# A change to a kernel

A Trainium2 kernel in raw Bass. Each change is traced through the code before it is run; then its result is given, and at the end why.

## The inputs

From the reference program:

~~~python
kernel_name = 'mk_lm_tower_d4_tok_ids256_r4_b9722d'
~~~

The reference program's inputs, by name, type and shape:

~~~text
x: int32 [4, 512]
mask_BSS_b0_1: bool [4, 512, 512]
fside_BSS_rel_dist: float32 [4, 512, 512]
L0_tok_atom_embed: float32 [100, 64]
L0_tok_neighbor_embed: float32 [100, 64]
L0_tok_w_rd: float32 [64]
L0_tok_w1: float32 [128, 64]
L0_tok_b1: float32 [64]
L0_tok_gamma: float32 [64]
L0_tok_beta: float32 [64]
L0_tok_w2: float32 [64, 64]
L0_tok_b2: float32 [64]
L0_attn_Wks: float32 [8, 64, 32]
L0_attn_Wqs: float32 [8, 64, 32]
L0_attn_Wvs: float32 [8, 64, 64]
L0_attn_Wo: float32 [8, 64, 64]
L0_ffn_gate_w: float32 [64, 16]
L0_ffn_gate_b: float32 [16]
L0_ffn_w1: float32 [16, 64, 128]
L0_ffn_b1: float32 [16, 128]
L0_ffn_w2: float32 [16, 128, 64]
L0_ffn_b2: float32 [16, 64]
L0_ffn_gamma: float32 [64]
L0_ffn_beta: float32 [64]
L1_attn_Wq: float32 [64, 64]
L1_attn_Wk: float32 [64, 64]
L1_attn_Wv: float32 [64, 64]
L1_ffn_W_gat: float32 [64, 16]
L1_ffn_att_src: float32 [4, 4]
L1_ffn_att_dst: float32 [4, 4]
L1_ffn_b_gat: float32 [16]
L1_ffn_ln_gamma: float32 [16]
L1_ffn_ln_beta: float32 [16]
L1_ffn_W1: float32 [4, 64, 128]
L1_ffn_b1: float32 [4, 128]
L1_ffn_W2: float32 [4, 128, 64]
L1_ffn_b2: float32 [4, 64]
L1_ffn_edge_index: int32 [2, 262144]
L2_attn_W_qkv: float32 [192, 64]
L2_attn_b_qkv: float32 [192]
L2_attn_kln_w: float32 [16, 1, 4]
L2_attn_kln_b: float32 [16, 1, 4]
L2_attn_vln_w: float32 [16, 1, 4]
L2_attn_vln_b: float32 [16, 1, 4]
L2_attn_W_proj: float32 [64, 64]
L2_attn_b_proj: float32 [64]
L2_ffn_router_w: float32 [8, 64]
L2_ffn_w1: float32 [8, 64, 64]
L2_ffn_b1: float32 [8, 64]
L2_ffn_w2: float32 [8, 64, 64]
L2_ffn_b2: float32 [8, 64]
L3_attn_Q: float32 [8, 32, 64]
L3_attn_K: float32 [8, 32, 64]
L3_attn_VO: float32 [8, 64, 64]
L3_ffn_ln1_w: float32 [64]
L3_ffn_ln2_w: float32 [64]
L3_ffn_wq: float32 [64, 64]
L3_ffn_wk: float32 [32, 64]
L3_ffn_wv: float32 [32, 64]
L3_ffn_wo: float32 [64, 64]
L3_ffn_router_w: float32 [8, 64]
L3_ffn_w1: float32 [8, 170, 64]
L3_ffn_w2: float32 [8, 64, 170]
L3_ffn_w3: float32 [8, 170, 64]
~~~

## The kernel

This version passes the check below. Parts that the changes do not touch are left out, as marked.

~~~python
from contextlib import ExitStack, contextmanager, nullcontext
import numpy as np
import concourse.bass as bass
from concourse import mybir
F32 = mybir.dt.float32
BF16 = mybir.dt.bfloat16
I32 = mybir.dt.int32
F8 = mybir.dt.float8e5
U8 = mybir.dt.uint8
U32 = mybir.dt.uint32
ALU = mybir.AluOpType
ACT = mybir.ActivationFunctionType
AX = mybir.AxisListType
P = 128
B, S, D = 4, 512, 64
NT = B * S // P
TB = S // P
# ... lines 18 to 23 left out
class Signal:
    def __init__(self, ctx, nc, name):
        self.sem = ctx.enter_context(nc.semaphore(name))
        self.count = 0
# ... lines 28 to 39 left out
CONSTS = {"ident": 128, "twin": 64, "pick": 16, "drop": 64, "last": 1, "lower": 128, "causal": 128, "iota": 128, "col": 1, "heads": 64, "cos": 512, "sin": 512, "hi": 16, "bins": 32, "own": 32, "eps": 2}
def constants():
# ... lines 42 to 48 left out
    at["ident"][:] = np.eye(P)
# ... lines 50 to 76 left out
def _program(nc, T, out, ctx):
# ... lines 78 to 85 left out
    PS = ctx.enter_context(nc.psum_tensor("PS", [P, 8, 512], F32))
    PSh = PS[:].rearrange("p b n -> p (b n)").bitcast(BF16).rearrange("p (b n) -> p b n", b=8)
    @contextmanager
    def stage(pe=0, act=0, dve=0, pool=0, trips=1):
        per = lambda n: n if trips > 1 else 0
        marks = [(tensor_done, pe), (scalar_done, act), (vector_done, dve), (pool_done, pool)]
        with nc.Block() as block:
            made = []
            def tally(signal, n, i=0):
                t = Tally(signal, signal.count, per(n), i)
# ... lines 96 to 100 left out
        for s, n in marks:
            assert any(t.k for t, _ in made if t.s is s) == bool(n), s.sem
            for t, _ in made:
                assert t.s is not s or t.k in (0, n), (s.sem.name, t.k, n)
            s.count += n * trips
# ... lines 106 to 123 left out
    for group, a, end in ((last_weights, 0, KEYS), (late_weights, KEYS, KEYS + EDGE)):
        for n in group:
            rows, cols = T["w_" + n].shape
            W["w_" + n] = late[0:rows, a:a + cols]
# ... lines 128 to 134 left out
    ident = C["ident"]
    def flat(t):
        return t[:].rearrange("p a b -> p (a b)")
    def transposed(src, dst, width=D):
        with stage(pe=NT, act=4) as (block, tallies):
            @block.tensor
            def _(eng):
                pe, _, _, _ = tallies()
                for t in range(NT):
                    cols = slice((t % 4) * P, (t % 4 + 1) * P)
                    if width == 2 * D:
                        nc.tensor.matmul(PS[0:D, t // 4, cols], src[:, t, :], ident, start=True, stop=True)
                        nc.tensor.matmul(PS[D:2 * D, t // 4, cols], src[:, t, :], ident, start=True, stop=True, skip_group_check=True).then_inc(pe.up(), 1)
                    else:
                        nc.tensor.transpose(PS[0:width, t // 4, cols], src[:, t, :], ident).then_inc(pe.up(), 1)
            @block.scalar
            def _(eng):
                pe, act, _, _ = tallies()
                for c in range(4):
                    eng.wait_ge(tensor_done.sem, pe.at(4 * c + 4))
                    nc.scalar.copy(dst[:, c * 512:(c + 1) * 512], PS[0:width, c, :]).then_inc(act.up(), 1)
    def normalised(src, dst, eps=LN_EPS, center=True, gamma=None, beta=None, turned=None, act_fn=None, eps_out=None):
# ... lines 157 to 189 left out
        if turned is not None:
            transposed(dst, turned, turned.shape[0])
# ... lines 192 to 223 left out
    def part(at, shape, dt=F32, rows=P):
        words = int(np.prod(shape)) * (1 if dt == U8 else 4) // 4
        v = arena[0:rows, at:at + words]
# ... lines 227 to 269 left out
    def softmax_attention(nh, G, batch, project, vo_src, vo_of, values, dst, scale, ones=1.0, causal=False, rope=None):
# ... lines 271 to 295 left out
        bank = lambda u: 2 * (number[u] % 3)
        base = {x: x.count for x in (vo_turned, vo_ready, xo_ready, proj_done, roped, qk_ready, rows_done, max_done, split_done, max_turned, max_ready, cols_done,
# ... lines 298 to 314 left out
        with nc.Block() as block:
            @block.tensor
            def _(eng):
# ... lines 318 to 330 left out
                def rows(s):
# ... lines 332 to 397 left out
                for s in range(TB):
                    rows(s)
                maxima(0)
                if TB < U:
                    rows(TB)
                eng.wait_ge(vo_ready.sem, at(vo_ready, 2))
                eng.wait_ge(xo_ready.sem, at(xo_ready, 3))
                for s in range(U + 1):
# ... lines 406 to 416 left out
                    if s + ahead < U:
                        rows(s + ahead)
# ... lines 419 to 428 left out
            def _(eng):
                def qk(g):
# ... lines 431 to 434 left out
                    nc.scalar.copy(QT[:, g % 3, :], PS[:, a, :]).then_inc(qk_ready.sem, 1)
                    nc.scalar.copy(KT[:, g % 3, :], PS[:, a + 1, :]).then_inc(qk_ready.sem, 1)
                def maxima(g):
                    eng.wait_ge(max_turned.sem, at(max_turned, g))
                    nc.scalar.copy(MT[:, g % 2, :], PSh[:, bank(("T", g, 0)), 0:S]).then_inc(max_ready.sem, 1)
                def contexts(g):
                    for p in range(NPAIR):
                        eng.wait_ge(mixed.sem, at(mixed, g * NPAIR + p))
                        nc.scalar.copy(CT[:, p, :], PS[:, 6 + p, :]).then_inc(ctx_ready.sem, 1)
# ... lines 444 to 573 left out
        for signal, k in ((vo_turned, 1), (vo_ready, 3), (xo_ready, 4), (proj_done, G * PU), (roped, 2 * PU * G if rope else 0), (qk_ready, 2 * G), (rows_done, U * NPAIR),
# ... lines 575 to 577 left out
            signal.count += k
# ... lines 579 to 582 left out
    turned = Signal(ctx, nc, "keys_turned")
# ... lines 584 to 589 left out
    def linear_attention(G, batch, project, vo_src, vo_of, values, dst, eps):
# ... lines 591 to 608 left out
        bank = lambda u: 2 * (number[u] % 3)
        base = {x: x.count for x in (vo_turned, vo_ready, xo_ready, proj_done, elu_part, qk_ready, diag_done, masked, turned, keys_ready, state_done, state_ready,
# ... lines 611 to 625 left out
        with nc.Block() as block:
# ... lines 627 to 631 left out
            def _(eng):
# ... lines 633 to 656 left out
                def turn(g):
                    a = slot(("T", g, 0))
                    for c in range(TB - 1):
                        ins = nc.tensor.transpose(PS[:, a, chunk(c)], KT[:, g % 3, chunk(c)], ident)
                    ins.then_inc(turned.sem, 1)
# ... lines 662 to 720 left out
            def _(eng):
# ... lines 722 to 733 left out
                for g in range(G):
                    a = bank(("T", g, 0))
                    eng.wait_ge(turned.sem, at(turned, g))
                    nc.scalar.copy(KK[:], PS[:, a, 0:(TB - 1) * P].rearrange("p (c n) -> p c n", n=P)).then_inc(keys_ready.sem, 1)
                    eng.wait_ge(state_done.sem, at(state_done, g))
                    nc.scalar.copy(SS[:], PS[:, a + 1, 0:(TB - 1) * D].rearrange("p (c n) -> p c n", n=D)).then_inc(state_ready.sem, 1)
                    if g + 2 < G:
                        elu(g + 2)
                    for p in range(2):
                        eng.wait_ge(mixed.sem, at(mixed, 2 * g + p))
                        nc.scalar.copy(CT[:, p, :], PS[:, 6 + p, :]).then_inc(ctx_ready.sem, 1)
# ... lines 745 to 809 left out
        for signal, k in ((vo_turned, 1), (vo_ready, 3), (xo_ready, 2), (proj_done, G), (elu_part, 4 * G), (qk_ready, 2 * G), (diag_done, 2 * G), (masked, 2 * G), (turned, G),
                          (keys_ready, G), (state_done, G), (state_ready, G), (mixed, 2 * G), (ctx_ready, 2 * G), (heads_out, 2 * G), (norm_step, 4 * G),
                          (heads_normed, 2 * G), (heads_added, 4 * G - 4), (last_added, 4)):
            signal.count += k
    def weight_products(pairs, dst, split):
        with stage(pe=1, act=1) as (block, tallies):
# ... lines 816 to 822 left out
            def _(eng):
                pe, act, _, _ = tallies()
                eng.wait_ge(tensor_done.sem, pe.at(1))
                nc.scalar.copy(dst[:, 0:len(pairs) * D], PS[0:D, 0, 0:len(pairs) * D]).then_inc(act.up(), 1)
# ... lines 827 to 851 left out
    def experts(E, T, rows, w1, w2, act_fn, gate, base, dst, b1=None, w3=None, b2=None, store=False, aside=None, block=None, entered=None, between=None):
        tiles = [(b, i) for b in range(B) for i in range(T)]
        U = len(tiles)
        u0, g0, d0, t0 = up_done.count, gates_done.count, down_done.count, turned_done.count
        h0, m0, k0, c0, a0 = hidden_done.count, mixed_done.count, gated_done.count, out_copied.count, out_added.count
# ... lines 857 to 864 left out
        with nullcontext(block) as block:
# ... lines 866 to 879 left out
            def _(eng):
                def up(n):
# ... lines 882 to 887 left out
                    ins = nc.tensor.matmul(PS[0:rows, up_bank(n), :], w1(i)[r], XT2[r, b * S:(b + 1) * S], start=True, stop=True)
                    if w3:
                        ins = nc.tensor.matmul(PS[0:rows, w3_bank(n), :], w3(i)[r], XT2[r, b * S:(b + 1) * S], start=True, stop=True)
# ... lines 891 to 903 left out
                def down(n):
# ... lines 905 to 917 left out
                    nc.tensor.matmul(PS[half(i), out_bank(b), :], w2(i), HG[0:rows, n % 4, :],
# ... lines 919 to 940 left out
            def _(eng):
                for n in range(U + LAG):
                    if n == RU:
                        entered["gates_out"]()
                    if n < U:
# ... lines 946 to 953 left out
                        nc.scalar.activation(HA[0:rows, n % 3, :], PS[0:rows, up_bank(n), :], act_fn, bias=bias).then_inc(hidden_done.sem, 1)
                    if n >= 3 and n - 3 < U and tiles[n - 3][1] == T - 1:
                        b = tiles[n - 3][0]
                        eng.wait_ge(down_done.sem, d0 + (b + 1) * T)
                        if b >= 2:
                            eng.wait_ge(turned_done.sem, t0 + b - 1)
                        nc.scalar.copy(OT[:, b % 2, :], PS[:, out_bank(b), :]).then_inc(out_copied.sem, 1)
            @block.vector
            def _(eng):
                for n in range(U + LAG + 2):
                    if n < U:
                        eng.wait_ge(hidden_done.sem, h0 + n + 1)
                        if w3:
                            ha = HA[0:rows, n % 3, :]
                            if n >= 2:
                                eng.wait_ge(gated_done.sem, k0 + n - 1)
                            nc.vector.tensor_tensor(HM[0:rows, n % 2, :], ha, PS[0:rows, w3_bank(n), :], ALU.mult).then_inc(mixed_done.sem, 1)
                            eng.wait_ge(mixed_done.sem, m0 + n + 1)
                            ha = HM[0:rows, n % 2, :]
                        else:
                            ha = HA[0:rows, n % 3, :]
                        eng.wait_ge(gates_done.sem, g0 + n + 1)
                        if n >= 4:
                            eng.wait_ge(down_done.sem, d0 + n - 3)
                        nc.vector.tensor_tensor(HG[0:rows, n % 4, :], ha, PS[0:rows, gate_bank(n), :], ALU.mult).then_inc(gated_done.sem, 1)
# ... lines 979 to 982 left out
                    if LAG + 1 <= n < U + LAG + 1 and tiles[n - LAG - 1][1] == T - 1:
                        b = tiles[n - LAG - 1][0]
                        y = slice(b * TB, (b + 1) * TB)
                        eng.wait_ge(turned_done.sem, t0 + b + 1)
                        nc.vector.tensor_tensor(dst[:, y, :], PS[:, out_bank(b), 0:TB * D].rearrange("p (t d) -> p t d", d=D), base[:, y, :], ALU.add).then_inc(out_added.sem, 1)
                eng.wait_ge(out_added.sem, a0 + B)
        for signal, k in ((up_done, U), (gates_done, U), (down_done, U), (turned_done, B), (hidden_done, U), (mixed_done, U if w3 else 0),
                          (gated_done, U), (out_copied, B), (out_added, B)):
            signal.count += k
# ... lines 992 to 1039 left out
    def features(w, srcs_T, dst, scale=None, bias=None):
        rows = dst.shape[0]
        with stage(pe=4, act=4) as (block, tallies):
            @block.tensor
            def _(eng):
                pe, _, _, _ = tallies()
                for c in range(4):
                    terms = w(c) if callable(w) else [(w, srcs_T[:, c * S:(c + 1) * S])]
                    for j, (l, r) in enumerate(terms):
                        ins = nc.tensor.matmul(PS[0:rows, c, :], l, r, start=(j == 0), stop=(j == len(terms) - 1))
                    ins.then_inc(pe.up(), 1)
            @block.scalar
            def _(eng):
                pe, act, _, _ = tallies()
                for c in range(4):
                    eng.wait_ge(tensor_done.sem, pe.at(c + 1))
                    nc.scalar.activation(dst[:, c * S:(c + 1) * S], PS[0:rows, c, :], ACT.Identity,
# ... lines 1057 to 1061 left out
    ids = part(14336, [N], I32, rows=ATOMS)
# ... lines 1063 to 1067 left out
    MV = sb("MV", [D, 8 * D])
# ... lines 1069 to 1071 left out
    NF = XT
# ... lines 1073 to 1146 left out
    def opening():
        with nc.Block() as block:
# ... lines 1149 to 1161 left out
            def _(eng):
                v = nc.gpsimd
                eng.wait_ge(first_in.sem, 16 * (2 + len(FIRST)))
                v.tensor_copy(identh[:], ident).then_inc(made.sem, 1)
                v.tensor_scalar(notident[:], ident, -1.0, 1.0, ALU.mult, ALU.add).then_inc(made.sem, 1)
# ... lines 1167 to 1278 left out
            def _(eng):
# ... lines 1280 to 1307 left out
                def turn(t):
# ... lines 1309 to 1312 left out
                    ins = nc.tensor.transpose(PS[0:D, t // TB, (t % TB) * P:(t % TB + 1) * P], X[:, t, :], ident)
# ... lines 1314 to 1325 left out
                for c in range(4):
                    nc.tensor.matmul(PS[0:D, c, :], w("atom_embed"), OH[:, c * S:(c + 1) * S], start=True, stop=True).then_inc(embedded.sem, 1)
                for t in range(NT):
                    ins = nc.tensor.matmul(PS[:, 4 + t // 8, (t % 8) * D:(t % 8 + 1) * D], OH[:, t * P:(t + 1) * P], w("neighbor_embed"), start=True, stop=True)
                    if t % 8 == 7:
                        ins.then_inc(near_done.sem, 1)
                bin_chunk(0)
                for b in range(B):
                    for j in range(TB):
                        near_sum(b, j)
                    bin_chunk(1 + b)
                for t in range(8):
                    joint(t)
                bin_chunk(5)
                for t in range(8, NT):
                    joint(t)
                for k in range(6, 10):
                    bin_chunk(k)
                for c in range(2):
                    for t in range(8):
                        turn(8 * c + t)
                    bin_chunk(10 + c)
                for c in range(2):
                    for t in range(8):
                        token(8 * c + t)
                    bin_chunk(12 + c)
                for k in range(14, NCH):
                    bin_chunk(k)
            @block.scalar
            def _(eng):
                eng.dma_start(ids[:], T["ids"].partition_broadcast(ATOMS)).then_inc(first_in.sem, 16)
                for n in FIRST:
                    eng.dma_start(W[n][:], held(n)).then_inc(first_in.sem, 16)
                for c in range(4):
                    eng.wait_ge(embedded.sem, c + 1)
                    nc.scalar.copy(ET[:, c * S:(c + 1) * S], PS[0:D, c, :]).then_inc(embed_out.sem, 1)
                for c in range(2):
                    eng.wait_ge(near_done.sem, c + 1)
                    nc.scalar.copy(NB[:, c * 8:(c + 1) * 8, :], PS[:, 4 + c, :].rearrange("p (t n) -> p t n", n=D)).then_inc(near_out.sem, 1)
                eng.wait_ge(keyed.sem, 5)
                def bins_out(m):
                    eng.wait_ge(binned.sem, 2 * m + 2)
                    for e in range(4):
                        own = slice(32 * e, 32 * e + 32)
                        nc.scalar.copy(counted_sets[own, 4 * m:4 * m + 4], PS[own, 6 + m % 2, :].rearrange("p (g n) -> p g n", n=P)[:, :, own]).then_inc(binned_out.sem, 1)
                for b in range(B):
                    eng.wait_ge(near_summed.sem, b + 1)
                    nc.scalar.activation(NF[:, b * S:(b + 1) * S], PS[0:D, b, :], ACT.Identity, bias=0.0, scale=w("w_rd")).then_inc(near_copied.sem, 1)
                    if b % 2 == 0:
                        bins_out(b // 2)
                bins_out(2)
                eng.wait_ge(spread_out.sem, 6)
                nc.scalar.activation(st[:, 3, :], st[:, 2, :], ACT.Sqrt).then_inc(rooted.sem, 1)
                bins_out(3)
                eng.wait_ge(spread_out.sem, 10)
                nc.scalar.activation(X[:], X[:], ACT.Silu).then_inc(lit.sem, 1)
                for c in range(4):
                    eng.wait_ge(lit_turned.sem, c + 1)
                    nc.scalar.copy(XT[:, c * S:(c + 1) * S], PS[0:D, c, :]).then_inc(lit_copied.sem, 1)
                    if c == 1:
                        bins_out(4)
                for m in range(5, SETS):
                    bins_out(m)
                eng.wait_ge(binned_out.sem, 4 * SETS)
    opening()
    picked = lambda e, n: pickh[:, e:e + 1].to_broadcast([P, n])
    one_gate = lambda e: [(slice(0, P), picked(e, P))]
    norm_steps = [Signal(ctx, nc, "norm_steps_q%d" % q) for q in range(4)]
    norm_roots = [Signal(ctx, nc, "norm_squares_and_roots_q%d" % q) for q in range(4)]
    gate_steps = [Signal(ctx, nc, "gate_steps_h%d" % h) for h in range(2)]
    gate_exps = [Signal(ctx, nc, "gate_exps_h%d" % h) for h in range(2)]
    weights_scaled = Signal(ctx, nc, "weights_scaled")
    table_set = Signal(ctx, nc, "table_set")
    idle = sb("idle", [P, 2])
    products_done = Signal(ctx, nc, "products_done")
# ... lines 1401 to 1406 stand in the diff
    gates_copied = Signal(ctx, nc, "even_gates_copied")
    gates_cast = Signal(ctx, nc, "odd_gates_copied")
    class Norm:
        def __init__(self, src, dst, eps=LN_EPS, center=True, gamma=None, beta=None, plus=None):
            self.src, self.dst, self.eps, self.center, self.gamma, self.beta, self.plus = src, dst, eps, center, gamma, beta, plus
            self.done = (5 if center else 3) + (gamma is not None) + (beta is not None)
            self.steps = self.done + (plus is not None)
    def entry(norms=(), turned=None, proj=(), gates=None, products=None, scales=(), late=False, aside=None, block=None, then=None, beside=None):
        quarter = lambda q: slice(q * TB, (q + 1) * TB)
        first = [sum(m.steps for m in norms[:i]) for i in range(len(norms))]
        NS = sum(m.steps for m in norms)
# ... lines 1418 to 1424 stand in the diff
        ready = first[-1] + norms[-1].done if norms else 0
        when = [{}, {}]
        single = len(proj) == 1
        bank = lambda j, h: 4 + 2 * (h if single else j)
        column = lambda t: t % 8 // 2 if single else t // 2
        with (nc.Block() if block is None else nullcontext(block)) as block:
            if aside is not None:
                @block.gpsimd
                def _(eng):
                    aside(eng)
            if late:
                @block.sync
                def _(eng):
                    eng.wait_ge(late_in.sem, 16 * len(LATE))
            @block.vector
            def _(eng):
                v = nc.vector
                def norm(m, i, q):
                    own, tq = norm_steps[q], quarter(q)
                    base = nv[q] + first[norms.index(m)]
                    root = na[q] + 2 * norms.index(m)
                    x = m.src[:, tq]
                    if i or base > nv[q]:
                        eng.wait_ge(own.sem, base + i)
                    k = i if m.center else i + 2
                    if k == 0:
                        v.reduce_sum(st[:, 0, tq], x, axis=AX.X).then_inc(own.sem, 1)
                    elif k == 1:
                        v.scalar_tensor_tensor(out=tA[:, tq], in0=bc(st[:, 0, tq], 2, D), scalar=-1.0 / D, in1=x, op0=ALU.mult, op1=ALU.add).then_inc(own.sem, 1)
                    elif k == 2:
                        eng.wait_ge(norm_roots[q].sem, root + 1)
                        v.reduce_sum(st[:, 2, tq], tB[:, tq], axis=AX.X).then_inc(own.sem, 1)
                    elif k == 3:
                        eng.wait_ge(norm_roots[q].sem, root + 2)
                        v.reciprocal(st[:, 3, tq], st[:, 3, tq]).then_inc(own.sem, 1)
                    elif k == 4:
                        v.tensor_tensor(m.dst[:, tq], tA[:, tq] if m.center else x, bc(st[:, 3, tq], 2, D), ALU.mult).then_inc(own.sem, 1)
                    elif k == 5 and m.gamma is not None:
                        v.tensor_tensor(m.dst[:, tq], m.dst[:, tq], bc(m.gamma, 1, TB), ALU.mult).then_inc(own.sem, 1)
                    elif k == 6 and m.beta is not None:
                        v.tensor_tensor(m.dst[:, tq], m.dst[:, tq], bc(m.beta, 1, TB), ALU.add).then_inc(own.sem, 1)
                    else:
                        s, l, r = m.plus
                        v.tensor_tensor(s[:, tq], l[:, tq], r[:, tq], ALU.add).then_inc(own.sem, 1)
                def projection(h):
                    eng.wait_ge(quarter_projected.sem, q0 + (2 * h + 2 if single else 4))
                    for j, (_, width, dst, bias) in enumerate(proj):
                        c, b = column(8 * h), bank(j, h)
                        p = PS[:, b:b + 2, c * width:(c + 4) * width].rearrange("p r (t n) -> p t r n", n=width)
                        d = dst[:, 8 * h:8 * h + 8].rearrange("p (t r) n -> p t r n", r=2)
                        if bias is None:
                            v.tensor_copy(d, p).then_inc(projection_out.sem, 1)
                        else:
                            v.tensor_tensor(d, p, bc(bc(bias, 1, 2), 1, 4), ALU.add).then_inc(projection_out.sem, 1)
                for w_, by in scales:
                    v.tensor_scalar(w_, w_, by, None, ALU.mult).then_inc(weights_scaled.sem, 1)
                for k in range(NS + 3):
                    for q in reversed(range(4)):
                        if 0 <= k - q < NS:
                            n = max(i for i in range(len(norms)) if first[i] <= k - q)
                            norm(norms[n], k - q - first[n], q)
                if products is not None and products[2] is not None:
# ... lines 1487 to 1492 stand in the diff
                    if proj:
                        for h in range(2):
                            projection(h)
                    return
                E, eps = gates
                W_ = max(E, 8)
                EX = tB[:, :, 0:E]
                half = lambda h: slice(8 * h, 8 * h + 8)
                count = list(gv)
                def did(h, ins):
                    ins.then_inc(gate_steps[h].sem, 1)
                    count[h] += 1
                    return count[h]
                def after(h, n):
                    eng.wait_ge(gate_steps[h].sem, n)
                def tops(h):
                    a = half(h)
                    if proj:
                        eng.wait_ge(projection_out.sem, o0 + len(proj) * (h + 1))
                    if E < 8:
                        after(h, did(h, v.memset(L16[:, a, E:8], -3.0e38)))
                    for t in range(8 * h, 8 * h + 8):
                        topped = did(h, v.max(top[:, t, :], L16[:, t, 0:W_]))
                    after(h, topped)
                    for t in range(8 * h, 8 * h + 8):
                        found = did(h, v.max_index(pos[:, t, :], top[:, t, :], L16[:, t, 0:W_]))
                    when[h]["apart"] = did(h, v.tensor_tensor(g2[:, 0, a], top[:, a, 1], top[:, a, 0], ALU.subtract))
                    if eps is not None:
                        when[h]["rest"] = did(h, v.tensor_tensor(EX[:, a], L16[:, a, 0:E], bc(top[:, a, 0], 2, E), ALU.subtract))
                    after(h, found)
                    placed = did(h, v.tensor_copy(posf[:, a], pos[:, a, 0:2]))
                    after(h, placed)
                    when[h]["first"] = did(h, v.tensor_tensor(G16[:, a, 0:E], bc(C["hi"][:, 0:E], 1, 8), bc(posf[:, a, 0], 2, E), ALU.is_equal))
                    when[h]["second"] = did(h, v.tensor_tensor(M16[:, a, 0:E], bc(C["hi"][:, 0:E], 1, 8), bc(posf[:, a, 1], 2, E), ALU.is_equal))
                def chain(h, i):
                    a = half(h)
                    g, m = G16[:, a, 0:E], M16[:, a, 0:E]
                    term = lambda k: G3[:, a, 16 * k:16 * k + E]
                    if i == 0:
                        if eps is not None:
                            eng.wait_ge(gate_exps[h].sem, ga[h] + 2)
                            when[h]["sum"] = did(h, v.reduce_sum(g2[:, 3, a], EX[:, a], axis=AX.X))
                    elif i == 1:
                        if eps is not None:
                            after(h, when[h]["sum"])
                            when[h]["sum"] = did(h, v.scalar_tensor_tensor(out=g2[:, 2, a], in0=g2[:, 3, a], scalar=eps, in1=g2[:, 1, a], op0=ALU.mult, op1=ALU.add))
                    elif i == 2:
                        if eps is not None:
                            after(h, when[h]["sum"])
                            when[h]["total"] = did(h, v.tensor_scalar(g2[:, 2, a], g2[:, 2, a], 1.0, None, ALU.add))
                        else:
                            eng.wait_ge(gate_exps[h].sem, ga[h] + 1)
                            when[h]["total"] = did(h, v.tensor_scalar(g2[:, 2, a], g2[:, 1, a], 1.0, None, ALU.add))
                    elif i == 3:
                        after(h, when[h]["total"])
                        when[h]["gate1"] = did(h, v.reciprocal(g2[:, 2, a], g2[:, 2, a]))
                    elif i == 4:
                        after(h, when[h]["gate1"])
                        when[h]["gate2"] = did(h, v.tensor_tensor(g2[:, 3, a], g2[:, 1, a], g2[:, 2, a], ALU.mult))
                        after(h, when[h]["first"])
                        when[h]["first"] = did(h, v.tensor_tensor(g, g, bc(g2[:, 2, a], 2, E), ALU.mult))
                    elif i == 5:
                        after(h, when[h]["gate2"])
                        after(h, when[h]["second"])
                        when[h]["second"] = did(h, v.tensor_tensor(m, m, bc(g2[:, 3, a], 2, E), ALU.mult))
                    elif i == 6:
                        after(h, when[h]["second"])
                        when[h]["both"] = did(h, v.tensor_tensor(g, g, m, ALU.add))
                    elif i in (7, 9, 11):
                        after(h, when[h]["both"])
                        when[h]["term"] = did(h, v.tensor_copy(term((i - 7) // 2), g))
                    else:
                        after(h, when[h]["term"])
                        when[h]["both"] = did(h, v.tensor_tensor(g, g, term((i - 8) // 2), ALU.subtract))
                for h in range(2):
                    if proj:
                        projection(h)
                    tops(h)
                for i in range(13):
                    for h in (0, 1):
                        if 0 <= i - h < 12:
                            chain(h, i - h)
                for h in range(2):
                    gate_steps[h].count = count[h]
                def gates_out(q):
                    eng.wait_ge(quarter_gates.sem, y0 + q + 1)
                    v.tensor_copy(GT2[:, q * S:(q + 1) * S], PS[:, 4 + q, :]).then_inc(gates_cast.sem, 1)
                gates_out(1)
                then["last_gates_out"] = lambda: gates_out(3)
            @block.scalar
            def _(eng):
                if norms:
                    nc.scalar.activation(idle[:, 0:1], C["eps"][:, 0:1], ACT.Sqrt).then_inc(table_set.sem, 1)
                for k in range(NS + 3):
                    for q in reversed(range(4)):
                        if not 0 <= k - q < NS:
                            continue
                        n = max(i for i in range(len(norms)) if first[i] <= k - q)
                        m, i, tq = norms[n], k - q - first[n], quarter(q)
                        energy = 2 if m.center else 0
                        if i == energy:
                            if m.center or n:
                                eng.wait_ge(norm_steps[q].sem, nv[q] + first[n] + i)
                            nc.scalar.activation(tB[:, tq], tA[:, tq] if m.center else m.src[:, tq], ACT.Square).then_inc(norm_roots[q].sem, 1)
                        if i == energy + 1:
                            eng.wait_ge(norm_steps[q].sem, nv[q] + first[n] + i)
                            nc.scalar.activation(st[:, 3, tq], st[:, 2, tq], ACT.Sqrt, bias=C["eps"][:, 0:1] if m.eps == LN_EPS else C["eps"][:, 1:2], scale=1.0 / D).then_inc(norm_roots[q].sem, 1)
                if products is not None:
                    eng.wait_ge(products_done.sem, p0 + 1)
                    nc.scalar.copy(products[1][:, 0:len(products[0]) * D], PS[0:D, 7, 0:len(products[0]) * D]).then_inc(products_copied.sem, 1)
                if gates is not None:
                    nc.scalar.activation(idle[:, 1:2], C["eps"][:, 0:1], ACT.Exp).then_inc(table_set.sem, 1)
# ... lines 1605 to 1611 stand in the diff
                    a = slice(8 * h, 8 * h + 8)
                    eng.wait_ge(gate_steps[h].sem, when[h]["apart"])
                    nc.scalar.activation(g2[:, 1, a], g2[:, 0, a], ACT.Exp).then_inc(gate_exps[h].sem, 1)
                    if gates[1] is not None:
                        eng.wait_ge(gate_steps[h].sem, when[h]["rest"])
                        nc.scalar.activation(tB[:, a, 0:gates[0]], tB[:, a, 0:gates[0]], ACT.Exp).then_inc(gate_exps[h].sem, 1)
                def gates_out():
                    for q in (0, 2):
                        eng.wait_ge(quarter_gates.sem, y0 + q + 1)
                        nc.scalar.copy(GT2[:, q * S:(q + 1) * S], PS[:, 4 + q, :]).then_inc(gates_copied.sem, 1)
                then["gates_out"] = gates_out
            @block.tensor
            def _(eng):
# ... lines 1625 to 1635 stand in the diff
                            ins = nc.tensor.matmul(PS[:, bank(j, t // 8) + t % 2, column(t) * width:(column(t) + 1) * width], turned[r, t * P:(t + 1) * P], w_[r], start=True, stop=True, skip_group_check=True)
                    ins.then_inc(quarter_projected.sem, 1)
                def dense(n):
                    for _ in range(n):
                        nc.tensor.matmul(PS[:, 6, :], identh[:], bc(identh[:], 1, TB), start=True, stop=True, skip_group_check=True)
                if norms:
                    dense(5 if len(norms) > 1 and norms[0].plus is not None else 4)
                if products is not None:
                    for n, (l, r) in enumerate(products[0]):
                        ins = nc.tensor.matmul(PS[0:D, 7, n * D:(n + 1) * D], l, r, start=True, stop=True)
                    ins.then_inc(products_done.sem, 1)
                long = len(norms) > 1 and norms[0].plus is not None
                for k in range(1, ready):
                    eng.wait_ge(norm_steps[0].sem, nv[0] + k)
                    dense(5 if long and k < ready - 1 else 3 if products is not None and not gates and len(norms) == 1 and k < ready - 1 else 1 if k == ready - 1 else 2)
                for q in range(5):
                    if turned is not None and q < 4:
                        turn(q)
                    if proj and q >= 1:
                        project(q - 1)
                if gates is None:
# ... lines 1657 to 1662 stand in the diff
                    eng.wait_ge(late_in.sem, 16 * len(LATE))
                def turn_gates():
                    for k in (20, 14, 8):
                        eng.wait_ge(gate_steps[0].sem, gate_steps[0].count - k)
                        dense(2)
                    for h in range(2):
                        eng.wait_ge(gate_steps[h].sem, gate_steps[h].count)
                        for q in (2 * h, 2 * h + 1):
                            for t in range(q * TB, (q + 1) * TB):
                                for r in range(2):
                                    ins = nc.tensor.matmul(PS[r * D:(r + 1) * D, 4 + q, (t - q * TB) * P:(t - q * TB + 1) * P], G3[:, t, :], identh[:], start=True, stop=True, skip_group_check=bool(r))
                            ins.then_inc(quarter_gates.sem, 1)
                then["turn_gates"], then["quarter_copied"] = turn_gates, z0
        for q in range(4):
            norm_steps[q].count += NS
            norm_roots[q].count += 2 * len(norms)
# ... lines 1679 to 1685 stand in the diff
        entry([Norm(H, X)], turned=XT2[:], products=([(w("a0_wvT")[:, h * D:(h + 1) * D], w("a0_wo")[:, h * D:(h + 1) * D]) for h in range(8)], MV, None))
        def project(g, k, j):
            b, n = divmod(g, 2)
            return [(slice(0, P), w("a0_wqk")[j * D:(j + 1) * D, n * P:(n + 1) * P], XT2[j * D:(j + 1) * D, b * S:(b + 1) * S])]
        linear_attention(2 * B, lambda g, j: g // 2, project, MV[:], lambda g, p: 2 * (g % 2) + p, X, H, 1e-9)
    def l0_ffn():
        then = {}
        with nc.Block() as block:
            entry([Norm(H, X)], turned=XT2[:], proj=[(w("f0_gate"), 16, L16, row("f0_gate_b"))], gates=(16, None), late=True, block=block, then=then)
            experts(16, 16, P, lambda e: w("f0_w1")[:, e // 2 * P:(e // 2 + 1) * P], lambda e: w("f0_w2")[:, e * D:(e + 1) * D],
                    ACT.Relu, one_gate, X, Y, b1=lambda e: w("f0_b1")[:, e:e + 1], b2=b2h[:, 0], aside=bins_folded, between=keys_drawn, block=block, entered=then)
    def l1_attn():
        entry([Norm(Y, X, gamma=row("f0_gamma"), beta=row("f0_beta"), plus=(H, H, X)), Norm(H, X)], turned=XT2[:])
        def project(g, k, j):
            return [(slice(r * D, (r + 1) * D), w("a1_w" + "qk"[j])[r * D:(r + 1) * D], XT2[r * D:(r + 1) * D, (2 * g + r) * S:(2 * g + r + 1) * S]) for r in range(2)]
        softmax_attention(2, B // 2, lambda g, j: 2 * g + j, project, w("a1_wv"), lambda g, p: 0, X, H, 1.0, ones=float(D) ** 0.5)
    C4 = 4
    HV, SV = 16, 20
    LAG = 4
    AHEAD = 8
    srclo, srchi, dstlo, dsthi = (part(6144 + k * (COLS // 2), [COLS // 2]).bitcast(BF16) for k in range(4))
    OHs = part(0, [2, C4, P // 2]).bitcast(BF16)
    OHd = part(512, [4, C4, P])
    OHsT = part(2560, [2, C4, P // 2]).bitcast(BF16)
    OHdT = part(3072, [2, C4, P // 2]).bitcast(BF16)
    spread = part(3584, [2, C4, 16, SV])
    assert 3584 + 2 * C4 * 16 * SV <= 6144 and 6144 + 2 * COLS <= 12800 and 12800 + COLS <= 15360
    tBf = tB[:].rearrange("p a b -> p (a b)")
    sm = [tBf[:, 256 + 16 * k:272 + 16 * k].rearrange("p (c h) -> p c h", c=C4) for k in range(6)]
    hatt = tBf[:, 384:448].rearrange("p (c v) -> p c v", c=C4)
    masks = sb("masks", [P, 4, C4, 2, 16], BF16)
    masksT = sb("masksT", [P, 2, P], BF16)
    away = sb("away", [P, 16 * (HV + 4)], BF16)
    vals = sb("vals", [P, 2, C4, SV])
    tabS = sb("tabS", [P, 3, HV, NT], BF16)
    tabD = sb("tabD", [P, 3, 4, NT], BF16)
    hn = sb("hn", [P, NT, 16])
    anode = sb("anode", [P, 2, NT, 4])
    peakT = sb("peakT", [8, 16])
    peakB = sb("peakB", [P, 8])
    trips = sb("trips", [P, 1], I32)
    agg = sb("agg", [P, NT, SV])
    sg = sb("sg", [P, 4, NT, 4])
    sl = sb("sl", [P, 2, NT, 4])
    ones8 = sb("ones8", [8, P])
    lone = sb("lone", [P, HV])
    lone_att = sb("lone_att", [P, 4])
    best = sb("best", [P, 8])
    spare = sb("spare", [P, 8])
    sm_rest = sb("sm_rest", [P, 4])
    whole = sb("whole", [P, 4 * C4], I32)
    parts_i = sb("parts_i", [P, 4, 4 * C4], I32)
    split = Signal(ctx, nc, "keys_split")
    g_tensor = Signal(ctx, nc, "graph_tensor_done")
    g_scalar = Signal(ctx, nc, "graph_scalar_done")
    g_vector = Signal(ctx, nc, "graph_vector_done")
    g_pool = Signal(ctx, nc, "graph_pool_done")
    def leaky(v, out, x):
        return v.scalar_tensor_tensor(out=out, in0=x, scalar=0.2, in1=x, op0=ALU.mult, op1=ALU.max)
    def vector_steps(steps, waits={}):
        with stage(dve=len(steps)) as (block, tallies):
            @block.vector
            def _(eng):
                _, _, dve, _ = tallies()
                for f in steps:
                    f(nc.vector).then_inc(dve.up(), 1)
                    eng.wait_ge(vector_done.sem, dve.at(dve.k))
    zeros_made = Signal(ctx, nc, "zeros_made")
    last_exps = Signal(ctx, nc, "last_exps")
    last_spread = Signal(ctx, nc, "last_spread")
    share_steps = Signal(ctx, nc, "share_steps")
    feature_steps = Signal(ctx, nc, "feature_steps")
    feature_root = Signal(ctx, nc, "feature_root")
    first_hots = Signal(ctx, nc, "first_one_hots")
    def graph_nodes():
        h4 = lambda: R[:, :, 0:16].rearrange("p t (h e) -> p t h e", e=4)
# ... lines 1762 to 1787 left out
    def graph_lone():
        with stage(pe=2, dve=3) as (block, tallies):
            @block.tensor
            def _(eng):
# ... lines 1792 to 1795 left out
                for b in range(2):
                    ins = nc.tensor.matmul(PS[b * D:(b + 1) * D, 5, 0:NT], bins[:], C["bins"][:, b * NT:(b + 1) * NT], start=True, stop=True, skip_group_check=bool(b))
# ... lines 1798 to 1834 left out
    def graph_peaks():
        vector_steps([lambda v: v.reduce_max(peak[:, 0:4], anode[:, 0].rearrange("p t h -> p h t"), axis=AX.X),
                      lambda v: v.memset(ones8[:], 1.0)])
        with stage(pe=2, dve=4) as (block, tallies):
            @block.tensor
            def _(eng):
                pe, _, dve, _ = tallies()
                nc.tensor.transpose(PS[0:6, 5, 0:P], peak[:, 0:6], ident).then_inc(pe.up(), 1)
# ... lines 1843 to 1845 left out
            def _(eng):
# ... lines 1847 to 1850 left out
                nc.vector.tensor_scalar(peakT[0:6, 8:14], ident[0:6, 0:6], peakT[0:6, 0:1], None, ALU.mult).then_inc(dve.up(), 1)
# ... lines 1852 to 1931 left out
    def graph_sums():
# ... lines 1933 to 1937 left out
        with nc.Block() as block:
            @block.tensor
            def _(eng):
                def f(i):
                    for s in range(4):
# ... lines 1943 to 1949 left out
                        for c in range(C4):
                            ins = nc.tensor.transpose(PS[:, 6, c * P:(c + 1) * P], OHd[:, s, c], ident)
# ... lines 1952 to 1964 left out
                        for c in range(C4):
                            rows = slice(32 * c, 32 * c + 32)
                            ins = nc.tensor.matmul(PS[:, c, 0:16 * (HV + 4)], masksT[rows, s % 2, :], away[rows], start=False, stop=True, skip_group_check=True)
# ... lines 1968 to 1970 left out
            def _(eng):
                def f(i):
                    for s in range(4):
                        eng.wait_ge(g_tensor.sem, at(i, s, 0, 1, PS_))
                        nc.scalar.copy(masksT[:, s % 2], PSh[:, 5, C4 * P:(C4 + 1) * P]).then_inc(g_scalar.sem, 1)
                        nc.scalar.copy(OHsT[:, s % 2], PSh[:, 5, 0:C4 * P].rearrange("p (c n) -> p c n", n=P)).then_inc(g_scalar.sem, 1)
                        nc.scalar.copy(OHdT[:, s % 2], PS[:, 6, :].rearrange("p (c n) -> p c n", n=P)).then_inc(g_scalar.sem, 1)
# ... lines 1978 to 2030 left out
    def graph_end():
# ... lines 2032 to 2038 left out
        with nc.Block() as block:
# ... lines 2040 to 2045 left out
            def _(eng):
                def turns(t):
# ... lines 2048 to 2053 left out
                    for c in range(C4):
                        ins = nc.tensor.transpose(PS[:, 6, c * P:(c + 1) * P], sOHd[:, t % 4, c], ident)
# ... lines 2056 to 2064 left out
                def values(t):
# ... lines 2066 to 2073 left out
                    for c in range(C4):
                        rows = slice(32 * c, 32 * c + 32)
                        ins = nc.tensor.matmul(PS[:, c, 0:16 * (HV + 4)], masksT[rows, t % 2, :], away[rows], start=False, stop=True, skip_group_check=True)
# ... lines 2077 to 2093 left out
            def _(eng):
                for t in range(STEPS):
                    eng.wait_ge(hots_turned.sem, t + 1)
                    nc.scalar.copy(masksT[:, t % 2], PSh[:, 5, C4 * P:(C4 + 1) * P]).then_inc(hots_copied.sem, 1)
                    nc.scalar.copy(OHsT[:, t % 2], PSh[:, 5, 0:C4 * P].rearrange("p (c n) -> p c n", n=P)).then_inc(hots_copied.sem, 1)
                    nc.scalar.copy(OHdT[:, t % 2], PS[:, 6, :].rearrange("p (c n) -> p c n", n=P)).then_inc(hots_copied.sem, 1)
# ... lines 2100 to 2215 left out
        table_set.count += 1
    def l1_ffn():
        entry([Norm(H, X)], turned=XT2[:], proj=[(w("g_w"), 16, hn, None)], aside=graph_zeros, beside=first_edges)
# ... lines 2219 to 2271 left out
    def l2_attn():
        entry([Norm(H, X)], turned=XT2[:], aside=kv_weights)
# ... lines 2274 to 2278 left out
        with nc.Block() as block:
# ... lines 2280 to 2333 left out
            def _(eng):
# ... lines 2335 to 2348 left out
                for q in range(B):
                    eng.wait_ge(mix_done.sem, q + 1)
                    nc.scalar.copy(MB[:, q, :], PS[0:D, 2 * q, D:2 * D]).then_inc(mix_out.sem, 1)
# ... lines 2352 to 2415 left out
        table_set.count += 1
    def l2_ffn():
        then = {}
        with nc.Block() as block:
            entry([Norm(H, X, plus=(H, H, X))], turned=XT2[:], proj=[(w("f2_router"), 8, L16[:, :, 0:8], None)], gates=(8, None), block=block, then=then)
            experts(8, 4, P, lambda g: w("f2_w1")[:, g // 2 * P:(g // 2 + 1) * P], lambda g: w("f2_w2")[:, g * D:(g + 1) * D],
                    ACT.Gelu, lambda g: [(slice(j * D, (j + 1) * D), picked(2 * g + j, D)) for j in range(2)], H, H, b1=lambda g: w("f2_b1")[:, g:g + 1], b2=b2h[:, 2], block=block, entered=then)
    def l3_attn():
        entry([Norm(H, X)], turned=XT2[:])
# ... lines 2425 to 2428 left out
    def l3_ffn():
        entry([Norm(H, X), Norm(X, R, eps=1e-6, center=False)], turned=XT2[:],
              products=([(w("f3_wv")[:, (h // 2) * D:(h // 2 + 1) * D], w("f3_wo")[:, h * D:(h + 1) * D]) for h in range(4)], MV, w("f3_ln1")[0:D]),
# ... lines 2432 to 2437 left out
        with nc.Block() as block:
            entry([Norm(X, R, eps=1e-6, center=False, gamma=row("f3_ln2"), plus=(Y, H, X))], turned=XT2[:],
                  proj=[(w("f3_router"), 8, L16[:, :, 0:8], None)], gates=(8, 1e-9), block=block, then=then)
            F = 114
# ... lines 2442 to 2451 left out
def laid_out(i):
# ... lines 2453 to 2503 left out
    NF, F = 12, 114
    rows = lambda a: np.pad(a.reshape(-1, D), ((0, NF * F - 8 * 170), (0, 0))).reshape(NF, F, D)
    W["f3_w1"], W["f3_w3"] = (halves(rows(g("L3_ffn_" + n)).transpose(0, 2, 1)) for n in ("w1", "w3"))
    W["f3_w2"] = ex(rows(g("L3_ffn_w2").transpose(0, 2, 1)))
# ... lines 2508 to 2519 left out
def kernel(**inputs):
# ... lines 2521 to 2524 left out
    T = {n: nc.dram_tensor("in_" + n, list(a.shape), mybir.dt.from_np(a.dtype), kind="ExternalInput").ap() for n, a in arrays.items()}
# ... lines 2526 to 2529 left out
~~~

## The check

Each version is built for the chip and then run in the instruction-level simulator with its race detector on. The run must end, and the outputs must be finite and agree with the reference within bounds. A version can fail by a data race, a semaphore race, a deadlock, NaN or inf, wrong values, a read of memory that it has not written, or a refusal by the build. The simulator fills memory that was never written with NaN and refuses most reads of bytes that still belong to an earlier tile.

## Change 1, to the kernel above

~~~diff
--- before.py
+++ after.py
@@ -1401,6 +1401,7 @@
     products_copied = Signal(ctx, nc, "products_copied")
     tiles_turned = Signal(ctx, nc, "tiles_turned")
     turned_copied = Signal(ctx, nc, "turned_copied")
+    turned_cast = Signal(ctx, nc, "second_half_copied")
     quarter_projected = Signal(ctx, nc, "quarter_projected")
     projection_out = Signal(ctx, nc, "projection_out")
     quarter_gates = Signal(ctx, nc, "quarter_gates_turned")
@@ -1418,7 +1419,7 @@
         nv, na = [s.count for s in norm_steps], [s.count for s in norm_roots]
         gv, ga = [s.count for s in gate_steps], [s.count for s in gate_exps]
         p0, c0 = products_done.count, products_copied.count
-        t0, x0, q0, o0 = tiles_turned.count, turned_copied.count, quarter_projected.count, projection_out.count
+        t0, x0, d0, q0, o0 = tiles_turned.count, turned_copied.count, turned_cast.count, quarter_projected.count, projection_out.count
         y0, z0, w0 = quarter_gates.count, gates_copied.count, weights_scaled.count
         rows = None if turned is None else turned.shape[0]
         out = norms[-1].dst if norms else None
@@ -1487,6 +1488,10 @@
                     eng.wait_ge(products_copied.sem, c0 + 1)
                     d = products[1][:, 0:len(products[0]) * D]
                     v.tensor_scalar(d, d, products[2], None, ALU.mult).then_inc(weights_scaled.sem, 1)
+                if turned is not None and rows > D:
+                    for q in range(4):
+                        eng.wait_ge(turned_copied.sem, x0 + q + 1)
+                        v.tensor_copy(turned[D:rows, q * S:(q + 1) * S], turned[0:D, q * S:(q + 1) * S]).then_inc(turned_cast.sem, 1)
                 if beside is not None:
                     beside(eng)
                 if gates is None:
@@ -1605,7 +1610,7 @@
                 if turned is not None:
                     for q in range(4):
                         eng.wait_ge(tiles_turned.sem, t0 + q + 1)
-                        nc.scalar.copy(turned[:, q * S:(q + 1) * S], PS[0:rows, q, :]).then_inc(turned_copied.sem, 1)
+                        nc.scalar.copy(turned[0:D, q * S:(q + 1) * S], PS[0:D, q, :]).then_inc(turned_copied.sem, 1)
                 if gates is None:
                     return
                 for h in range(2):
@@ -1625,11 +1630,11 @@
                 def turn(q):
                     eng.wait_ge(norm_steps[q].sem, nv[q] + ready)
                     for t in range(q * TB, (q + 1) * TB):
-                        for r in range(rows // D):
-                            ins = nc.tensor.matmul(PS[r * D:(r + 1) * D, q, (t - q * TB) * P:(t - q * TB + 1) * P], out[:, t, :], ident, start=True, stop=True, skip_group_check=bool(r))
+                        ins = nc.tensor.matmul(PS[0:D, q, (t - q * TB) * P:(t - q * TB + 1) * P], out[:, t, :], ident, start=True, stop=True)
                     ins.then_inc(tiles_turned.sem, 1)
                 def project(q):
                     eng.wait_ge(turned_copied.sem, x0 + q + 1)
+                    eng.wait_ge(turned_cast.sem, d0 + q + 1)
                     for t in range(q * TB, (q + 1) * TB):
                         for j, (w_, width, _, _) in enumerate(proj):
                             r = slice((t % 2) * D, (t % 2 + 1) * D)
@@ -1657,6 +1662,7 @@
                     return
                 if turned is not None:
                     eng.wait_ge(turned_copied.sem, x0 + 4)
+                    eng.wait_ge(turned_cast.sem, d0 + 4)
                 if proj:
                     eng.wait_ge(projection_out.sem, o0 + 2 * len(proj))
                 if late:
@@ -1679,7 +1685,7 @@
         for h in range(2):
             gate_exps[h].count += 0 if gates is None else 1 + (gates[1] is not None)
         for signal, k in ((weights_scaled, len(scales) + (products is not None and products[2] is not None)), (products_done, int(products is not None)),
-                          (products_copied, int(products is not None)), (tiles_turned, 4 if turned is not None else 0), (turned_copied, 4 if turned is not None else 0),
+                          (products_copied, int(products is not None)), (tiles_turned, 4 if turned is not None else 0), (turned_copied, 4 if turned is not None else 0), (turned_cast, 4 if turned is not None and rows > D else 0),
                           (table_set, bool(norms) + (gates is not None)), (quarter_projected, 4 if proj else 0), (projection_out, 2 * len(proj)), (quarter_gates, 4 if gates else 0), (gates_copied, 2 if gates else 0), (gates_cast, 2 if gates else 0)):
             signal.count += k
     def l0_attn():
~~~

### Trace

1. The diff, hunk by hunk.
- Hunk 1: new semaphore `turned_cast`.
- Hunk 2: `d0 = turned_cast.count` read at the top of `entry`.
- Hunk 3: VectorE gains four copies `turned[0:D, q*S:(q+1)*S]` to `turned[D:rows, ...]`, each behind `turned_copied >= x0+q+1`, each incrementing `turned_cast`.
- Hunk 4: the ScalarE copy narrows to `turned[0:D]` from `PS[0:D, q, :]`.
- Hunk 5: `turn(q)` writes only `PS[0:D, q]`; `project(q)` also waits `turned_cast >= d0+q+1`.
- Hunk 6: the gated tensor path also waits `turned_cast >= d0+4`.
- Hunk 7: `turned_cast.count` grows by 4 when `rows > D`.

2. Shapes. Every printed call passes `turned=XT2[:]`. `l0_attn` reads `XT2[j * D:(j + 1) * D, ...]` with j up to 1, so rows = 128 > D = 64. The guard `rows > D` is true in each printed call, and the tensor waits on `turned_cast` have increments to meet them. Each new copy moves 64 partitions by 512 columns, from partitions 0-63 to 64-127.

3. Is the new copy legal? It has one SBUF input and an SBUF output of one tensor, so one dtype, and each operand takes its partitions from dim 0. The Trainium skill, VectorE page, has the compiler back end compare start partitions among the SBUF inputs of `tensor_tensor`-type instructions; a single-input copy has nothing to compare. Its model of held instructions treats input and output start quadrants separately, and its hang needs two SBUF tensor inputs in different quadrants. Source and destination partitions are disjoint, so the overlap warning for the 2-port mode does not apply. Start partitions 0 and 64 are quadrant boundaries.

4. Counts, first call (`l0_attn`, x0 = d0 = t0 = 0). `turn(0)` increments `tiles_turned` to 1. ScalarE waits 1, copies, and raises `turned_copied` to 1. VectorE waits 1, copies, and raises `turned_cast` to 1. For q = 3 all values are 4. After the call d0 becomes 4. In `l0_ffn`, `project(0)` waits 5, `project(3)` waits 8 and the hunk 6 wait is 8. One engine increments each semaphore, four times a call, matching hunk 7.

5. Values. The old r = 0 and r = 1 matmuls had identical operands (`out[:, t, :], ident`), so partitions 64-127 of `turned` held a duplicate of 0-63. The new copy reproduces it bit for bit. The remaining matmul has `start=True` on disjoint columns of bank q with nothing accumulating. The removed r loop held no waits. Within `entry`, `PS[D:2D, q]` was read only by the ScalarE copy, which is now narrowed.

6. Is there a wait cycle? VectorE order: scales, norms, `products_copied` wait, four copies, `beside`, `projection`. The copies need ScalarE's copies. Before those, ScalarE waits on `norm_steps`, `products_done` and `tiles_turned`. TensorE's `turn(q)` waits on `norm_steps[q] >= nv[q] + ready`, all issued on VectorE before the copies. TensorE order is turn(0), turn(1), project(0), turn(2), project(1), turn(3), project(2), project(3). `project(0)` needs cast 1, which needs only turn(0). `project(2)` needs cast 3, which needs turn(2), already issued. VectorE's fourth copy needs turn(3), which follows project(1), which needs cast 2, already done. `projection(h)` comes after all four copies. The body of `first_edges` is left out; it runs after the copies, which do not wait on it. The printed chain has no cycle.

7. Read after write inside `entry`. The source bytes `turned[0:64, q]` are written by ScalarE, and the wait `turned_copied >= x0+q+1` orders the VectorE read after that write. `project(q)` reads `turned[r, t*P:(t+1)*P]`, r = 64:128 for odd t, with t in quarter q: columns 512q to 512q+511. The new wait `d0+q+1` covers exactly those columns. Both TensorE and VectorE only read the lower half, in SBUF.

8. Readers in `experts`. `up(n)` reads `XT2[r, b*S:(b+1)*S]` in the same block as `entry`. It is issued on TensorE after `eng.wait_ge(turned_cast.sem, d0 + 4)`, which the gated path reaches whenever `turned` is given. All four upper halves are complete by then.

9. Readers after an ungated `entry` with no `proj` (`l0_attn`, `l1_attn`, `l2_attn`, `l3_attn`, the first of `l3_ffn`). Here TensorE returns at `if gates is None` with no wait on `turned_cast`, and VectorE returns with its last copy unwaited. Is the attention's read of `XT2[64:128]` ordered? In the old code TensorE did not wait on `turned_copied` on this path either, and ScalarE ended on its copies with no trailing wait. The ordering therefore comes from the end of `entry`'s own `nc.Block()`. The printed `transposed` shows the same reliance on block ends: its ScalarE copies end the block unwaited, and so do `weight_products` and `features`. `projection` with `gates is None` (`l1_ffn`, writing `hn`) ends the block on VectorE copies with no trailing wait, so VectorE writes cross a block end too. The block exit code is not printed, and the opening waits of the attention programs are left out. Some blocks do end in explicit waits (`out_added >= a0 + B`, `binned_out`), which leaves a small doubt. The printed lines show no unordered pair.

10. Write after read. After the first call, the earlier readers of `XT2[64:128]` are TensorE matmuls of the previous layer, in a previous block. There is also a semaphore chain: those matmuls precede `turn(q)` on TensorE, whose increment gates the ScalarE copy, which gates the VectorE write. The Trainium skill, PSUM page, states that matmuls start and complete in program order, so `tiles_turned` implies the earlier reads have finished.

11. Neighbours on VectorE. Before the copies: the `plus` step or the `tensor_scalar` on `MV`, which touch neither half of `XT2`. The four copies write disjoint column ranges and read none of each other's output. After them: `projection` reads PSUM banks 4-7 and writes `L16` or `hn`. The copies add no PSUM access, and banks 0-3 keep one TensorE writer and one ScalarE reader ordered by `tiles_turned`.

12. Unwritten PSUM and resources. `PS[64:128, 0:4]` is no longer written by `turn`. Later printed full-partition readers of those banks (such as `QT`, `KT`, `HA`) follow their own matmuls. The `start=False` matmuls onto `PS[:, c]` in the graph stages have their opening matmuls left out. One more semaphore is taken from the 256 on the core, of which some are reserved; the total cannot be formed from the printed lines. No SBUF is added.

13. Weighing. Counts agree, values are identical, and the printed waits have no cycle. The riskiest new access is TensorE's read of `XT2[64:128]`, now written by VectorE. It is closed by `turned_cast >= d0+q+1` in `project`, by `d0 + 4` for the experts, and by the block end for ungated calls. The residual risks are a race at that block end and a refusal of the 64-partition shifted copy, and neither follows from a printed line. The forecast is a pass.

Verdict before the run: it passes the check (chance of passing: 85 in 100).

### Result

The version passed the check. It also gave the right result on a Trainium2 chip.

## Why change 1 passed

A near version failed with a data race:

~~~text
PsumBankConflict: PSUM bank conflict (core 0): Activation READ(PS) and the earlier DVE READ(PS) both use PSUM bank 0, partitions 0-31, and nothing orders them: the earlier instruction is DVE instruction #260 and engine Activation is only synchronized with DVE instructions through #254.
Prior Instruction I-1242 : DVE TensorCopy wait:S[tiles_turned]>=1 out=[dt.float32@XT2_set+131072:[[2048, 64], [1, 512]]] in=[dt.float32@PS_set:[[4096, 64], [1, 512]]]  update:S[second_half_copied]++1
Current Instruction I-1271 : ACT TensorCopy wait:S[tiles_turned]>=1 out=[dt.float32@XT2_set:[[2048, 64], [1, 512]]] in=[dt.float32@PS_set:[[4096, 64], [1, 512]]]  update:S[turned_copied]++1
~~~

From that version to this one:

~~~diff
--- before.py
+++ after.py
@@ -1491,6 +1491,6 @@
                 if turned is not None and rows > D:
                     for q in range(4):
-                        eng.wait_ge(tiles_turned.sem, t0 + q + 1)
-                        v.tensor_copy(turned[D:rows, q * S:(q + 1) * S], PS[0:D, q, :]).then_inc(turned_cast.sem, 1)
+                        eng.wait_ge(turned_copied.sem, x0 + q + 1)
+                        v.tensor_copy(turned[D:rows, q * S:(q + 1) * S], turned[0:D, q * S:(q + 1) * S]).then_inc(turned_cast.sem, 1)
                 if beside is not None:
                     beside(eng)
~~~

The place most open to breakage is the new VectorE copy that fills `turned[D:rows, ...]`. It reads `turned[0:D, q * S:(q + 1) * S]` in SBUF behind `eng.wait_ge(turned_copied.sem, x0 + q + 1)`, so ScalarE remains the only reader of `PS[0:D, q, :]`, and VectorE reads only bytes that ScalarE has finished writing. TensorE's reads of the upper half wait on `turned_cast` at `d0 + q + 1` in `project` and at `d0 + 4` on the gated path with `turned`; after the ungated calls with no `proj` the block end orders them.

The near version shows what the SBUF source prevents. There VectorE copied from `PS[0:D, q, :]` behind `tiles_turned`, the same wait as ScalarE's copy. The message names the pair: I-1242 (DVE, updates `second_half_copied`) and I-1271 (ACT, updates `turned_copied`), both waiting `tiles_turned>=1`, both reading bank 0, partitions 0-31, with nothing ordering them.

The rule is in the Trainium skill, PSUM — Partial Sum Buffer, and the message agrees: two engines may not touch one bank × quadrant at once, read against read included; colliding readers mostly get wrong data. No chip run of the near version is shown (not run). The original kernel had the same ScalarE wait, with no second reader of that bank. With the new source, the old `tiles_turned` wait would not order ScalarE's write before VectorE's read (not run).

The trace in hindsight. Steps 7 and 11 decided it: `turned_copied >= x0+q+1` orders the SBUF read, and the copies add no PSUM reader to banks 0-3. The counts of step 4 hold (5, 8, 8). One detail of step 11 is false: where the last norm has no `plus` and nothing scales `MV`, as in `l0_attn` and `l0_ffn`, the VectorE instruction before the copies is the `k == 4` multiply into `m.dst`. It writes `X`, not `XT2`, so the step's conclusion stands. 

Step 2 inferred 128 rows from slices of `XT2`, whose declaration is left out. Steps 6, 9 and 12 rested on left-out lines: `first_edges`, the block exit and the attention programs' opening waits, the graph stages' opening matmuls. The result settles both doubts of step 13: the build accepted the copy shifted by 64 partitions, the chip gave the right result with it, and the race detector reported nothing at the ungated block ends.

To carry over. When a change gives a second engine part of a PSUM evacuation, check whether both engines read the same bank × quadrant behind the same producer wait, since two reads also collide. If the second engine copies from the first engine's SBUF output instead, it must be ordered after that copy, here by the wait on that copy's semaphore.
